# A change to a kernel

A Trainium2 kernel in raw Bass. Each change is traced through the code before it is run; then its result is given, and at the end why.

## The inputs

From the reference program:

~~~python
kernel_name = 'mk_seq_preln_d1_jaxref_r8_28c167'
~~~

The reference program's inputs, by name, type and shape:

~~~text
L0_attn_hidden_states: float32 [4, 1024, 256]
L0_attn_in_proj_w: float32 [768, 256]
L0_attn_dt_proj_w: float32 [256, 128]
L0_attn_dt_proj_b: float32 [256]
L0_attn_A_log: float32 [256, 32]
L0_attn_D_param: float32 [256]
L0_attn_out_proj_w: float32 [256, 256]
L0_attn_gate_w: float32 [704, 256]
L0_attn_up_w: float32 [704, 256]
L0_attn_down_w: float32 [256, 704]
L0_attn_norm1_w: float32 [256]
L0_attn_norm2_w: float32 [256]
L0_ffn_W1: float32 [1024, 256]
L0_ffn_W2: float32 [256, 1024]
L0_ffn_W3: float32 [1024, 256]
~~~

## The kernel

This version passes the check below. Parts that the changes do not touch are left out, as marked.

~~~python
from contextlib import ExitStack
import concourse.bass as bass
from concourse import mybir
F32 = mybir.dt.float32
F32R = mybir.dt.float32r
ALU = mybir.AluOpType
ACT = mybir.ActivationFunctionType
P = 128
D = 256
KD = D // P
SEQ = 1024
T = 512
SUB = T // P
TILES = 4 * SEQ // T
NS = 32
GH = 4
UH = 32
U = 2 * UH
FF = 704
GB = 5
H = 1024
HB = H // P
EPS = 1e-5
LAST = TILES - 1
def unit_channel(u):
    j = u % UH
    return 8 * (j % 4) + j // 4
PRE = {"uT", "dtr", "xb", "dtp0", "dtp1", "c0"}
MID = {"z", "c1"}
WIDE = 1.8
PLAN = ([("z", 0, 2, 1.2)]
        + [("uT", k, 4, .3) for k in range(2)]
        + [("c1", 0, 2, 1.2)]
        + [("out", k, 4, .43) for k in range(2)]
        + [("dtr", 0, 2, WIDE), ("xb", 0, 2, WIDE)]
        + [("hT", k, 4, .11) for k in range(2)]
        + [s for f in range(GB) for s in (("gate", f, 2, .86), ("up", f, 2, .86))] + [("gate", GB, 2, .86)]
        + [("down", k, 12, .43) for k in range(2)]
        + [("z", 1, 2, WIDE), ("c0", 0, 2, WIDE)]
        + [("xT", k, 4, .11) for k in range(2)]
        + [s for f in range(HB) for s in (("w1", f, 2, .86), ("w3", f, 2, .86))
           + ((("dtp0", 0, 1, .86),) if f == 1 else ())]
        + [("dtp1", 0, 1, .86)]
        + [("w2", k, 16, .43) for k in range(2)])
GAP = 5
AFTER = {("uT", 0): (None, 2), ("out", 0): (None, 4), ("hT", 0): (("out", 1), GAP), ("xT", 0): (("down", 1), GAP)}
RING = 3
FIRST_SLOT, LAST_SLOT = 0, 62
X_SLOT = 58
XL_SLOT = 4
SUM_COST = .9
# ... lines 52 to 69 left out
STEPS, ENDS = next(placed for placed in (place_steps(r / 100) for r in range(120, 300)) if placed)
USES = len(PLAN) + (-len(PLAN)) % RING
BANK = {step[:2]: q % RING for q, step in enumerate(PLAN)}
def build(nc, x, in_w, dt_w, dt_b, a_log, d_par, out_w, gu_w, down_w, n1, n2, w1, w3, w2, ident, pick, ysel, had, out):
    with ExitStack() as ctx:
        def sb(name, shape, dt=F32):
            return ctx.enter_context(nc.sbuf_tensor(name, shape, dt))
        def bank(name):
            return ctx.enter_context(nc.psum_tensor(name, [P, T], F32))
        def sem(name):
            return ctx.enter_context(nc.semaphore(name))
# ... lines 81 to 85 left out
        w1_s = sb("w1_s", [P, KD, H])
        w3_s = sb("w3_s", [P, KD, H])
        w2_s = sb("w2_s", [P, HB, D])
        ident_s = sb("ident_s", [P, P])
        pick_s = sb("pick_s", [P, 64 * NS], F32R)
        ysel_s = sb("ysel_s", [P, 60])
        an_s = sb("an_s", [P, U])
        par_s = sb("par_s", [P, 8])
        half_s = sb("half_s", [P, 8])
        kdt = sb("kdt", [P, 2, 2, T], F32R)
        kdx = sb("kdx", [P, 2, 2, T], F32R)
        b_s = sb("b_s", [P, 2, T])
        c_s = sb("c_s", [P, 2, T])
        xr_s = sb("xr_s", [P, 2, 2, T])
        zs_s = sb("zs_s", [P, 2, T])
        bt_s = sb("bt_s", [P, 4, T])
        h_s = sb("h_s", [P, 4, T])
        hc_s = sb("hc_s", [P, 8, T])
        carry = sb("carry", [P, U])
        yz_s = sb("yz_s", [P, 2, T])
        tok = sb("tok", [P, SUB, D])
        uT_s = sb("uT_s", [P, 2, KD, T])
        kept = sb("kept", [P, 2, 2, SUB])
        dtr_s = sb("dtr_s", [P, T])
        xb_s = sb("xb_s", [P, T])
        sp_e = sb("sp_e", [P, T])
        sp_l = sb("sp_l", [P, T])
        sp_r = sb("sp_r", [P, T])
        sp_w = sb("sp_w", [P, T])
# ... lines 115 to 129 left out
        sq = sb("sq", [P, SUB])
        p_dt = [bank(f"p_dt{k}") for k in range(2)]
# ... lines 132 to 138 left out
        w_in, w_gu, w_out, w_an, w_zero, w_pick, w_had, w_w2, w_w2c = (
            sem(f"w_{n}") for n in ("in", "gu", "out", "an", "zero", "pick", "had", "w2", "w2c"))
        pe_dt, pe_dx, pe_y = sem("pe_dt"), sem("pe_dx"), sem("pe_y")
        mm = {s: sem(f"mm_{s}") for s in ("uT", "dtr", "xb", "dtp", "z", "c0", "c1", "out", "hT", "gate", "up", "down", "xT",
                                         "w1", "w3", "w2")}
        a_dA, a_u, a_uT, a_xl, a_dtr, a_xb = (sem(f"a_{n}") for n in ("dA", "u", "uT", "xl", "dtr", "xb"))
        a_c = [sem(f"a_c{h}") for h in range(2)]
        a_abs, a_rel, a_e, a_l, a_dth, a_dxh, a_zt = (sem(f"a_{n}") for n in
                                                     ("abs", "rel", "e", "l", "dth", "dxh", "zt"))
        a_sq, a_hn, a_hT, a_gt, a_xn, a_xT, a_ft, a_car = (sem(f"a_{n}") for n in
                                                          ("sq", "hn", "hT", "gt", "xn", "xT", "ft", "car"))
        v_bt, v_sc, v_st, v_mv, v_ve, v_zs, v_w, v_ln, v_c, v_dtl, v_dxl, v_kept = (sem(f"v_{n}") for n in
                                                               ("bt", "sc", "st", "mv", "ve", "zs", "w", "ln", "c", "dtl", "dxl", "kept"))
        v_yf, v_yz, v_h, v_ms, v_ga, v_mh, v_x1, v_st2, v_mv2, v_ve2 = (
            sem(f"v_{n}") for n in ("yf", "yz", "h", "ms", "ga", "mh", "x1", "st2", "mv2", "ve2"))
        v_fa, v_hd, v_o = sem("v_fa"), sem("v_hd"), sem("v_o")
        g_rr, g_rr2 = sem("g_rr"), sem("g_rr2")
        g_hc, g_r, g_r2, g_r3, g_s, g_dt, g_dx, g_hx = (sem(f"g_{n}") for n in
                                                            ("hc", "r", "r2", "r3", "s", "dt", "dx", "hx"))
        x_t = x.rearrange("b s d -> (b s) d")
        out_t = out.rearrange("b s d -> (b s) d")
        def rows(dram, t):
            return dram[bass.ds(t * T, T), :].rearrange("(s p) d -> p s d", p=P)
        def bodies(eng, body):
            body(-1, 1, True, False, False)
            body(0, 0, True, True, False)
            body(1, 1, True, True, True)
            with eng.Fori(1, LAST // 2) as pair:
                body(pair * 2, 0, True, True, True)
                body(pair * 2 + 1, 1, True, True, True)
            body(LAST - 1, 0, True, True, True)
            body(LAST, 1, False, True, True)
            body(LAST + 1, 0, False, False, True)
        def known(i):
            return isinstance(i, int)
        def from_tile(i, least):
            return not known(i) or i >= least
        block = ctx.enter_context(nc.Block())
        @block.sync
        def _(sp):
            sp.dma_start(par_s[:, 0:2], n1).then_inc(l_w["a"], 16)
            sp.dma_start(par_s[:, 2:4], n2).then_inc(l_w["a"], 16)
            sp.dma_start(par_s[:, 4:6], dt_b).then_inc(l_w["a"], 16)
            sp.dma_start(par_s[:, 6:8], d_par).then_inc(l_w["a"], 16)
            sp.dma_start(in_s[:, :, :, :], in_w).then_inc(l_w["b"], 16)
            sp.dma_start(ident_s[:, :], ident).then_inc(l_w["c"], 16)
            sp.dma_start(dtw_s[:, :, :], dt_w).then_inc(l_w["c"], 16)
            sp.dma_start(an_s[:, :], a_log).then_inc(l_w["c"], 16)
            sp.dma_start(hd_s[:, 0:4, :].rearrange("p a b -> p (a b)"), pick).then_inc(l_w["c"], 16)
            sp.dma_start(ysel_s[:, :], ysel).then_inc(l_w["c"], 16)
            sp.dma_start(tok[:, :, :], rows(x_t, 0)).then_inc(l_x, 16)
            def body(i, par, pre, units, post):
                nt = i + 1
                if known(i) and i == -1:
                    sp.dma_start(had_s, had).then_inc(l_w["d"], 16)
                    sp.wait_ge(w_pick, 1)
                    sp.dma_start(hd_s[:, 0:4, :].rearrange("p a (b d) -> p (a b) d", d=D), w2).then_inc(l_w["d"], 16)
                    sp.dma_start(out_s[:, :, :], out_w).then_inc(l_w["e"], 16)
                    sp.dma_start(gu_s[:, :, :, :], gu_w).then_inc(l_w["e"], 16)
                    sp.dma_start(down_s[:, 0:GB, :], down_w[:, 0:GB, :]).then_inc(l_w["e"], 16)
                    sp.dma_start(down_s[0:64, GB, :], down_w[0:64, GB, :]).then_inc(l_w["e"], 16)
                    sp.dma_start(w1_s[:, :, :], w1).then_inc(l_w["e"], 16)
                    sp.dma_start(w3_s[:, :, :], w3).then_inc(l_w["e"], 16)
                if post:
                    if from_tile(i - 1, 1):
                        sp.wait_ge(l_out, (i - 1) * 16)
                    sp.dma_start(xo[:, :, :], rows(x_t, i - 1)).then_inc(l_xo, 16)
                if pre:
                    sp.wait_ge(a_xb, nt + 1)
                    for h in range(2):
                        for g in range(GH):
                            sp.dma_start(xr_s[g:P:GH, 1 - par, h, :], xb_s[NS * h:NS * h + NS, :])\
                              .then_inc(l_xrep, 16)
                    for h in range(2):
                        if h == 1 and (not known(i) or nt < LAST):
                            sp.dma_start(tok[:, :, :], rows(x_t, nt + 1)).then_inc(l_x, 16)
                        if units:
                            sp.wait_ge(v_bt, i * U + UH * (h + 1))
                        for g in range(GH):
                            sp.dma_start(b_s[NS * g:NS * g + NS, h, :], xb_s[64 + NS * h:96 + NS * h, :])\
                              .then_inc(l_b[h], 16)
                        sp.wait_ge(a_dth, nt * 2 + h + 1)
                        sp.wait_ge(v_dtl, nt * 2 + h + 1)
                        sp.wait_ge(a_dxh, nt * 2 + h + 1)
                        sp.wait_ge(v_dxl, nt * 2 + h + 1)
                        if units:
                            sp.wait_ge(pe_dt, i * U + UH * (h + 1))
                        for k, st in ((kdt, st_dt), (kdx, st_dx)):
                            for part in range(2):
                                for q in range(2):
                                    sp.dma_start(k[64 * part:64 * part + 64, h, q, :].bitcast(F32),
                                                 st[64 * q:64 * q + 64, part, :].bitcast(F32)).then_inc(l_k[h], 16)
            bodies(sp, body)
            sp.wait_ge(l_out, 16 * TILES)
        @block.tensor
        def _(pe):
# ... lines 235 to 238 left out
            def done(stage, k, tile):
                s, per = freed[stage]
                k = {"dtp1": 1}.get(stage, k)
                if (stage, k) == ("gate", GB):
                    s = v_mh
                pe.wait_ge(s, tile * per + k + 1)
            def tile_of(stage, i):
                return i + 1 if stage in PRE else i if stage in MID else i - 1
            def bank_free(q, i, on):
# ... lines 248 to 258 left out
                if from_tile(i, 2):
                    stage = [PLAN[p] for p in uses if PLAN[p][0] not in PRE | MID][-1][0]
                    s, per = freed[stage]
                    pe.wait_ge(s, (i - 1) * per)
            def spread(i, u):
                h, p = u // UH, unit_channel(u)
                n = i * U + u
                sel = pick_s[:, P * (p % 16):P * (p % 16) + P]
                if u % UH == 0:
                    pe.wait_ge(l_k[h], (i + 1) * 128)
                if u >= 2 or from_tile(i, 1):
                    pe.wait_ge(v_bt, n - 1)
                nc.tensor.matmul(p_dx[u % 2][:, :], sel, kdx[:, h, p // 16, :], start=True, stop=True)\
                    .then_inc(pe_dx, 1)
                if u >= 2 or from_tile(i, 1):
                    pe.wait_ge(v_sc, n - 1)
                nc.tensor.matmul(p_dt[u % 2][:, :], sel, kdt[:, h, p // 16, :], start=True, stop=True)\
                    .then_inc(pe_dt, 1)
            def sum_states(i, m):
                pe.wait_ge(g_hc, i * U + 4 * m + 4)
                if m % 8 == 0 and (m or from_tile(i, 1)):
                    pe.wait_ge(v_yf, i * 2 + m // 8)
                for j in range(4):
                    u = 4 * m + j
                    row = unit_channel(u) % 8
                    last = nc.tensor.matmul(p_y[32 * j:32 * j + 32, :], ysel_s[:, 28 - 4 * row:60 - 4 * row],
                                            hc_s[:, u % 8, :], start=(m % 8 == 0), stop=(m % 8 == 7))
                last.then_inc(pe_y, 1)
            def dense(q, j, i, par, on):
                stage, k, n, _ = PLAN[q]
                t = tile_of(stage, i)
                ps = ring[q % RING]
                if j == 0:
                    bank_free(q, i, on)
                if stage in ("uT", "hT", "xT"):
                    src, ready = {"uT": (a_u, 1), "hT": (a_hn, 1), "xT": (a_xn, 1)}[stage]
                    if j == 0:
                        pe.wait_ge(src, t + 1)
                    ins = nc.tensor.transpose(ps[:, P * j:P * j + P], tok[:, j, P * k:P * k + P], ident_s[:, :])
                elif stage in ("dtr", "xb", "c0", "c1", "z"):
                    blk = {"dtr": 0, "xb": 1, "c0": 2, "c1": 3, "z": 4}[stage] + k
                    pe.wait_ge(a_uT, t * 2 + j + 1)
                    u_par = 1 - par if stage in PRE else par
                    ins = nc.tensor.matmul(ps[:, :], in_s[:, j, blk, :], uT_s[:, u_par, j, :],
                                           start=(j == 0), stop=(j == 1))
                elif stage in ("dtp0", "dtp1"):
                    pe.wait_ge(a_dtr, t + 1)
                    ins = nc.tensor.matmul(ps[:, :], dtw_s[:, int(stage[3]), :], dtr_s[:, :], start=True, stop=True)
                elif stage == "out":
                    s, c = 2 * k + j // 2, j % 2
                    if j == 0:
                        pe.wait_ge(v_yz, t * 2 + 2)
                    ins = nc.tensor.matmul(ps[:, D * (j // 2):D * (j // 2) + D], yz_s[:, c, P * s:P * s + P],
                                           out_s[:, c, :], start=(c == 0), stop=(c == 1))
                elif stage in ("gate", "up"):
                    blk = 2 * k + (stage == "up")
                    pe.wait_ge(a_hT, t * 2 + j + 1)
                    ins = nc.tensor.matmul(ps[:, :], gu_s[:, j, blk, :], nT[:, j, :], start=(j == 0), stop=(j == 1))
                elif stage == "down":
                    s, f = 2 * k + j // 6, j % 6
                    if k == 0:
                        pe.wait_ge(v_mh, t * 6 + f + 1)
                    src = m5_s[:, P * s:P * s + P] if f == GB else hd_s[:, f, P * s:P * s + P]
                    ins = nc.tensor.matmul(ps[:, D * (j // 6):D * (j // 6) + D], src, down_s[:, f, :],
                                           start=(f == 0), stop=(f == GB))
                elif stage in ("w1", "w3"):
                    w = w1_s if stage == "w1" else w3_s
                    pe.wait_ge(a_xT, t * 2 + j + 1)
                    ins = nc.tensor.matmul(ps[:, :], w[:, j, P * k:P * k + P], nT[:, j, :],
                                           start=(j == 0), stop=(j == 1))
                else:
                    s, f = 2 * k + j // 8, j % 8
                    if k == 0:
                        pe.wait_ge(v_hd, t * 8 + f + 1)
                    ins = nc.tensor.matmul(ps[:, D * (j // 8):D * (j // 8) + D], hd_s[:, f, P * s:P * s + P],
                                           w2_s[:, f, :], start=(f == 0), stop=(f == HB - 1))
                if j == n - 1:
                    ins.then_inc(mm[stage[:3] if stage[:3] == "dtp" else stage], 1)
            def transform_w2():
                pe.wait_ge(w_had, 6)
                pe.wait_ge(a_c[0], 1)
                pe.wait_ge(a_rel, 2)
                for k in range(4):
                    ps = ring[k] if k < RING else p_y
                    nc.tensor.matmul(ps[:, :], had_s, hd_s[:, 4 + k, :], start=True, stop=True).then_inc(w_w2, 1)
            def body(i, par, pre, units, post):
                def on(stage):
                    return pre if stage in PRE else units if stage in MID else post
                for u in range(U):
                    if known(i) and i == -1 and u == ENDS["dtp1", 0] + 1:
                        transform_w2()
                    if known(i) and i == 0 and u == 0:
                        pe.wait_ge(w_w2c, 4)
                        pe.wait_ge(w_out, 2)
                        pe.wait_ge(w_gu, 2)
                        pe.wait_ge(w_zero, 3)
                    if (units if u + 2 < U else pre):
                        spread(i + (u + 2) // U, (u + 2) % U)
                    if u == 2 and post:
                        sum_states(i - 1, 15)
                    if units and u >= 6 and (u - 6) % 4 == 0:
                        sum_states(i, (u - 6) // 4)
                    for q, j in STEPS.get(u, []):
                        if on(PLAN[q][0]):
                            dense(q, j, i, par, on)
            pe.wait_ge(w_pick, 1)
            pe.wait_ge(w_in, 2)
            pe.wait_ge(l_w["c"], 80)
            bodies(pe, body)
        @block.scalar
        def _(act):
            A = nc.scalar.activation
            act.wait_ge(l_w["a"], 64)
            act.wait_ge(l_w["b"], 16)
            for k in range(KD):
                A(in_s[:, k, :, :], in_s[:, k, :, :], ACT.Copy, scale=par_s[:, k:k + 1]).then_inc(w_in, 1)
            act.wait_ge(l_w["c"], 80)
            A(an_s[:, :], an_s[:, :], ACT.Exp).then_inc(w_an, 1)
            act.wait_ge(w_an, 1)
            A(an_s[:, :], an_s[:, :], ACT.Copy, scale=-1.0).then_inc(w_an, 1)
            act.wait_ge(w_an, 2)
            def scale_weights():
                act.wait_ge(l_w["e"], 96)
                act.wait_ge(w_zero, 3)
                A(out_s[:, :, :], out_s[:, :, :], ACT.Copy, scale=0.5).then_inc(w_out, 1)
                A(down_s[:, :, :], down_s[:, :, :], ACT.Copy, scale=0.5).then_inc(w_out, 1)
                for k in range(KD):
                    A(gu_s[:, k, :, :], gu_s[:, k, :, :], ACT.Copy, scale=par_s[:, 2 + k:3 + k]).then_inc(w_gu, 1)
            def keep_w2():
                for k in range(4):
                    act.wait_ge(w_w2, k + 1)
                    src = (ring[k] if k < RING else p_y)[:, :].rearrange("p (b d) -> p b d", d=D)
                    A(w2_s[:, 2 * k:2 * k + 2, :], src, ACT.Copy).then_inc(w_w2c, 1)
            def decay(i, u):
                act.wait_ge(pe_dt, i * U + u + 1)
                c = UH * (u // UH) + unit_channel(u)
                A(p_dt[u % 2][:, :], p_dt[u % 2][:, :], ACT.Exp, scale=an_s[:, c:c + 1]).then_inc(a_dA, 1)
            def keep_states(i, u):
                act.wait_ge(v_sc, i * U + u + 2)
                A(carry[:, u:u + 2], h_s[:, u % 4:u % 4 + 2, T - 1], ACT.Copy).then_inc(a_car, 1)
            def normalise(dst, src, scale, bias, signal):
                for s in range(SUB):
                    if bias is None:
                        ins = A(dst[:, s, :], src[:, s, :], ACT.Copy, scale=scale[:, s:s + 1])
                    else:
                        ins = A(dst[:, s, :], src[:, s, :], ACT.Identity, scale=scale[:, s:s + 1],
                                bias=bias[:, s:s + 1])
                ins.then_inc(signal, 1)
            def softplus(t, u, h):
                s0 = ENDS[f"dtp{h}", 0]
                m = t * 2 + h
                if u == s0 + 1:
                    act.wait_ge(mm["dtp"], m + 1)
                    if h or from_tile(t, 1):
                        act.wait_ge(v_c, m)
                        act.wait_ge(g_dt, m)
                    v = ring[BANK[f"dtp{h}", 0]][:, :]
                    A(sp_e[:, :], v, ACT.Abs, bias=par_s[:, 4 + h:5 + h]).then_inc(a_abs, 1)
                    A(sp_r[:, :], v, ACT.Relu, bias=par_s[:, 4 + h:5 + h]).then_inc(a_rel, 1)
                    act.wait_ge(a_abs, m + 1)
                    A(sp_e[:, :], sp_e[:, :], ACT.Exp, scale=-1.0).then_inc(a_e, 1)
                if u == s0 + 3:
                    act.wait_ge(v_w, m + 1)
                    if h or from_tile(t, 1):
                        act.wait_ge(v_dtl, m)
                    A(sp_l[:, :], sp_w[:, :], ACT.Ln).then_inc(a_l, 1)
                if u == s0 + 8:
                    if h:
                        act.wait_ge(l_k[0], (t + 1) * 128)
                    elif from_tile(t, 1):
                        act.wait_ge(l_k[1], t * 128)
                    act.wait_ge(g_dt, m + 1)
                    A(st_dt[:, 0, :], sp_l[:, :], ACT.Copy).then_inc(a_dth, 1)
                    act.wait_ge(g_dx, m + 1)
                    A(st_dx[:, 0, :], sp_w[:, :], ACT.Copy).then_inc(a_dxh, 1)
            def body(i, par, pre, units, post):
                nt, pt, other = i + 1, i - 1, 1 - par
                for u in range(U):
                    if known(i) and i == -1 and u == ENDS["dtp0", 0] + 5:
                        scale_weights()
                    if known(i) and i == -1 and u == ENDS["dtp1", 0] + 5:
                        keep_w2()
                    if (units if u + 1 < U else pre):
                        decay(i + (u + 1) // U, (u + 1) % U)
                    if units and par == 0 and u >= 2 and u % 2 == 0:
                        keep_states(i, u - 2)
                    if units:
                        for k in range(2):
                            if u == ENDS["z", k] + 1:
                                act.wait_ge(mm["z"], i * 2 + k + 1)
                                if from_tile(i, 1):
                                    act.wait_ge(v_yz, i * 2 - 1 + k)
                                A(zs_s[:, k, :], ring[BANK["z", k]][:, :], ACT.Tanh, scale=0.5).then_inc(a_zt, 1)
                        if u == ENDS["c1", 0] + 1:
                            act.wait_ge(mm["c1"], i + 1)
                            if from_tile(i, 1):
                                act.wait_ge(g_hc, i * U)
                            A(c_s[:, 1, :], ring[BANK["c1", 0]][:, :], ACT.Copy).then_inc(a_c[1], 1)
                    if pre:
                        if u == 0:
                            act.wait_ge(g_r, nt + 1)
                            normalise(tok, tok, rs[:, 0, SUB:], mb[:, 0, SUB:], a_u)
                        for k in range(2):
                            if u == ENDS["uT", k] + 1:
                                act.wait_ge(mm["uT"], nt * 2 + k + 1)
                                if from_tile(i, 1):
                                    act.wait_ge(mm["z"], i * 2)
                                A(uT_s[:, other, k, :], ring[BANK["uT", k]][:, :], ACT.Copy).then_inc(a_uT, 1)
                        if u == ENDS["c0", 0] + 1:
                            act.wait_ge(mm["c0"], nt + 1)
                            if units:
                                act.wait_ge(g_hc, i * U + UH)
                            A(c_s[:, 0, :], ring[BANK["c0", 0]][:, :], ACT.Copy).then_inc(a_c[0], 1)
                        if u == ENDS["dtr", 0] + 1:
                            act.wait_ge(mm["dtr"], nt + 1)
                            if from_tile(nt, 1):
                                act.wait_ge(mm["dtp"], nt * 2)
                            A(dtr_s[:, :], ring[BANK["dtr", 0]][:, :], ACT.Copy).then_inc(a_dtr, 1)
                        if u == ENDS["xb", 0] + 1:
                            act.wait_ge(mm["xb"], nt + 1)
                            if from_tile(nt, 1):
                                act.wait_ge(l_xrep, nt * 128)
                                act.wait_ge(l_b[0], nt * 64)
                                act.wait_ge(l_b[1], nt * 64)
                            A(xb_s[:, :], ring[BANK["xb", 0]][:, :], ACT.Copy).then_inc(a_xb, 1)
                        for h in range(2):
                            softplus(nt, u, h)
# ... lines 486 to 502 left out
                    if post:
                        if u == ENDS["out", 1] + 3:
                            act.wait_ge(g_r2, pt + 1)
                            if pre:
                                act.wait_ge(mm["uT"], nt * 2 + 2)
                            normalise(tok, res, rs[:, 1, :], None, a_hn)
                        for k in range(2):
                            if u == ENDS["hT", k] + 1:
                                act.wait_ge(mm["hT"], pt * 2 + k + 1)
                                if from_tile(pt, 1):
                                    act.wait_ge(mm["w3"], pt * HB)
                                A(nT[:, k, :], ring[BANK["hT", k]][:, :], ACT.Copy).then_inc(a_hT, 1)
                            if u == ENDS["xT", k] + 1:
                                act.wait_ge(mm["xT"], pt * 2 + k + 1)
                                act.wait_ge(mm["gate"], (pt + 1) * (GB + 1))
                                A(nT[:, k, :], ring[BANK["xT", k]][:, :], ACT.Copy).then_inc(a_xT, 1)
                        for f in range(GB + 1):
                            if u == ENDS["gate", f] + 1:
                                act.wait_ge(mm["gate"], pt * (GB + 1) + f + 1)
                                if f >= 2:
                                    act.wait_ge(v_mh, pt * (GB + 1) + f - 1)
# ... lines 524 to 526 left out
                                A(th_s[0:n, f % 2, :], ring[BANK["gate", f]][0:n, :], ACT.Tanh, scale=0.5)\
                                    .then_inc(a_gt, 1)
                        if u == ENDS["down", 1] + 2:
                            act.wait_ge(g_r3, pt + 1)
                            act.wait_ge(mm["hT"], pt * 2 + 2)
                            normalise(tok, res, rs[:, 2, :], mb[:, 1, :], a_xn)
                        for f in range(HB):
                            if u == ENDS["w1", f] + 1:
                                act.wait_ge(mm["w1"], pt * HB + f + 1)
                                if f >= 2:
                                    act.wait_ge(v_hd, pt * HB + f - 1)
                                else:
                                    act.wait_ge(v_mh, (pt + 1) * (GB + 1))
                                A(th_s[:, f % 2, :], ring[BANK["w1", f]][:, :], ACT.Tanh, scale=0.5)\
                                    .then_inc(a_ft, 1)
                if units and par == 0:
                    keep_states(i, U - 2)
            bodies(act, body)
        @block.vector
        def _(dve):
            V = nc.vector
            V.memset(half_s[:, :], -0.5).then_inc(w_zero, 1)
            V.memset(m5_s[:, :], 0.0).then_inc(w_zero, 1)
            V.memset(down_s[64:P, GB, :], 0.0).then_inc(w_zero, 1)
            dve.wait_ge(w_zero, 3)
            dve.wait_ge(l_w["c"], 80)
            V.tensor_copy(pick_s[:, :], hd_s[:, 0:4, :].rearrange("p a b -> p (a b)")).then_inc(w_pick, 1)
            def butterflies():
                dve.wait_ge(l_w["d"], 32)
                for n, d in enumerate((4, 2, 1)):
                    if n:
                        dve.wait_ge(w_had, 2 * n)
                    a, b = (0, 4) if n % 2 == 0 else (4, 0)
                    src, dst = (hd_s[:, o:o + 4, :].rearrange("p a (b c) -> p (a b c)", c=D)
                                .rearrange("p (o two e) -> p o two e", two=2, e=d * D) for o in (a, b))
                    V.tensor_tensor(dst[:, :, 0, :], src[:, :, 0, :], src[:, :, 1, :], ALU.add).then_inc(w_had, 1)
                    V.tensor_tensor(dst[:, :, 1, :], src[:, :, 0, :], src[:, :, 1, :], ALU.subtract)\
                        .then_inc(w_had, 1)
            def drive(i, u):
                h = u // UH
                n = i * U + u
                if u % UH == 0:
                    dve.wait_ge(l_b[h], (i + 1) * 64)
                dve.wait_ge(pe_dx, n + 1)
                if u >= 4 or from_tile(i, 1):
                    dve.wait_ge(v_sc, n - 3)
                V.tensor_tensor(bt_s[:, u % 4, :], p_dx[u % 2][:, :], b_s[:, h, :], ALU.mult)\
                    .then_inc(v_bt, 1)
            def scan(i, par, u):
                n = i * U + u
                dve.wait_ge(a_dA, n + 1)
                dve.wait_ge(v_bt, n + 1)
                if u >= 4 or from_tile(i, 1):
                    dve.wait_ge(g_hc, n - 3)
                if par == 0 and u >= 4:
                    dve.wait_ge(a_car, i * (UH // 2) + (u - 4) // 2 + 1)
                if par:
                    dve.wait_ge(a_car, (i - 1) * (UH // 2) + max(u // 2 + 1, UH if u < 4 else 0))
                V.tensor_tensor_scan(h_s[:, u % 4, :], p_dt[u % 2][:, :], bt_s[:, u % 4, :],
                                     carry[:, u:u + 1] if par else 0.0, ALU.mult, ALU.add).then_inc(v_sc, 1)
            def gate_y(t, par, h):
                m = t * 2 + h
                dve.wait_ge(pe_y, t * (U // 4) + 8 * h + 8)
                if from_tile(t, 1):
                    dve.wait_ge(mm["out"], t * 2)
                V.scalar_tensor_tensor(out=yz_s[:, h, :], in0=xr_s[:, par, h, :], scalar=par_s[:, 6 + h:7 + h],
                                       in1=p_y[:, :], op0=ALU.mult, op1=ALU.add).then_inc(v_yf, 1)
            def gate_z(t, par, h):
                dve.wait_ge(v_yf, t * 2 + h + 1)
                dve.wait_ge(v_zs, t * 2 + h + 1)
                V.tensor_tensor(yz_s[:, h, :], yz_s[:, h, :], zs_s[:, h, :], ALU.mult).then_inc(v_yz, 1)
            def x_stats(t, s):
                if s == 0:
                    dve.wait_ge(l_x, (t + 1) * 16)
                if from_tile(t, 1):
                    dve.wait_ge(v_ve, t)
                for k in (s, s + 1):
                    V.bn_stats(bn[:, 0, k, :], tok[:, k, :]).then_inc(v_st, 1)
            def x_moments(t):
                dve.wait_ge(v_st, t * 4 + 4)
                V.tensor_copy(nm[:, 1, 4:5], half_s[:, 0:1])
                for s in range(SUB):
                    V.bn_aggr(mv[:, 0, s, :], bn[:, 0, s, :]).then_inc(v_mv, 1)
                dve.wait_ge(v_mv, t * 4 + 4)
                if from_tile(t, 1):
                    dve.wait_ge(g_r, t)
                V.tensor_scalar(ve[:, 0, 0:SUB], mv[:, 0, :, 1], EPS, None, ALU.add)
                V.tensor_scalar(ve[:, 0, SUB:], mv[:, 0, :, 1], 1.0 + EPS, EPS * EPS, ALU.mult, ALU.add)
                V.tensor_scalar(nm[:, 0, 0:SUB], mv[:, 0, :, 0], -1.0, None, ALU.mult)
                V.tensor_scalar(nm[:, 0, SUB:], mv[:, 0, :, 0], -1.0, None, ALU.mult).then_inc(v_ve, 1)
            def body(i, par, pre, units, post):
                nt, pt, other = i + 1, i - 1, 1 - par
                for u in range(U):
# ... lines 620 to 677 left out
                    if post:
                        for k in range(2):
                            two = slice(2 * k, 2 * k + 2)
                            def view(stage):
                                return ring[BANK[stage, k]][:, :].rearrange("p (s d) -> p s d", d=D)
# ... lines 683 to 717 left out
                        for f in range(GB + 1):
                            m = pt * (GB + 1) + f
                            n = 64 if f == GB else P
                            if u == ENDS["gate", f] + 2:
                                dve.wait_ge(a_gt, m + 1)
                                V.scalar_tensor_tensor(out=th_s[0:n, f % 2, :], in0=th_s[0:n, f % 2, :], scalar=1.0,
                                                       in1=ring[BANK["gate", f]][0:n, :], op0=ALU.add, op1=ALU.mult)\
                                    .then_inc(v_ga, 1)
                            if u == (ENDS["up", f] + 2 if f < GB else ENDS["gate", f] + 2):
                                dve.wait_ge(v_ga, m + 1)
                                if f < GB:
                                    dve.wait_ge(mm["up"], pt * GB + f + 1)
                                if from_tile(pt, 1):
                                    dve.wait_ge(mm["w2"], pt * 2)
                                    dve.wait_ge(mm["down"], pt * 2)
                                up = ring[BANK["gate", f]][64:P, :] if f == GB else ring[BANK["up", f]][:, :]
                                V.tensor_tensor(m5_s[0:64, :] if f == GB else hd_s[:, f, :], th_s[0:n, f % 2, :], up,
                                                ALU.mult).then_inc(v_mh, 1)
                        for f in range(HB):
                            m = pt * HB + f
                            if u == min(ENDS["w1", f] + 2, U - 1):
                                dve.wait_ge(a_ft, m + 1)
                                V.scalar_tensor_tensor(out=th_s[:, f % 2, :], in0=th_s[:, f % 2, :], scalar=1.0,
                                                       in1=ring[BANK["w1", f]][:, :], op0=ALU.add, op1=ALU.mult)\
                                    .then_inc(v_fa, 1)
                            if u == min(ENDS["w3", f] + 2, U - 1):
                                dve.wait_ge(v_fa, m + 1)
                                dve.wait_ge(mm["w3"], m + 1)
                                dve.wait_ge(mm["down"], pt * 2 + 2)
                                V.tensor_tensor(hd_s[:, f, :], th_s[:, f % 2, :], ring[BANK["w3", f]][:, :],
                                                ALU.mult).then_inc(v_hd, 1)
            x_stats(0, 0)
            x_stats(0, 2)
            x_moments(0)
            bodies(dve, body)
        @block.gpsimd
        def _(pool):
            G = nc.gpsimd
            pool.wait_ge(w_zero, 3)
            def x_norm(t):
                pool.wait_ge(v_ve, t + 1)
                if from_tile(t, 1):
                    pool.wait_ge(v_kept, t)
                    pool.wait_ge(a_u, t)
                G.tensor_tensor(rs[:, 0, :], ve[:, 0, :], half_s[:, :], ALU.pow).then_inc(g_rr, 1)
                pool.wait_ge(g_rr, t + 1)
                G.tensor_tensor(mb[:, 0, :], nm[:, 0, :], rs[:, 0, :], ALU.mult).then_inc(g_r, 1)
            def body(i, par, pre, units, post):
                nt, pt, other = i + 1, i - 1, 1 - par
                for u in range(U):
                    if units:
                        h = u // UH
                        pool.wait_ge(v_sc, i * U + u + 1)
                        if u % UH == 0:
                            pool.wait_ge(a_c[h], i + 1)
                        if u >= 8 or from_tile(i, 1):
                            pool.wait_ge(pe_y, i * (U // 4) + u // 4 - 1)
                        G.tensor_tensor(hc_s[:, u % 8, :], h_s[:, u % 4, :], c_s[:, h, :], ALU.mult)\
                            .then_inc(g_hc, 1)
                    if pre:
                        if u == X_SLOT + 3 and (not known(i) or nt < LAST):
                            x_norm(nt + 1)
                        for h in range(2):
                            s0, m = ENDS[f"dtp{h}", 0], nt * 2 + h
                            if u == s0 + 4:
                                pool.wait_ge(v_c, m + 1)
                                G.tensor_tensor(sp_l[:, :], sp_l[:, :], sp_w[:, :], ALU.subtract).then_inc(g_s, 1)
                            if u == s0 + 5:
                                pool.wait_ge(a_rel, m + 1)
                                pool.wait_ge(g_s, m + 1)
                                G.tensor_tensor(sp_l[:, :], sp_l[:, :], sp_r[:, :], ALU.add).then_inc(g_dt, 1)
                            if u == s0 + 7:
                                pool.wait_ge(g_dt, m + 1)
                                pool.wait_ge(l_xrep, (nt + 1) * 128)
                                G.tensor_tensor(sp_w[:, :], sp_l[:, :], xr_s[:, other, h, :], ALU.mult)\
                                    .then_inc(g_dx, 1)
                    if post:
                        if u == ENDS["out", 1] + 2:
                            pool.wait_ge(v_ms, pt + 1)
                            if from_tile(pt, 1):
                                pool.wait_ge(a_hn, pt)
                            G.tensor_tensor(rs[:, 1, 0:SUB], ve[:, 1, 0:SUB], half_s[:, 0:SUB], ALU.pow)\
                                .then_inc(g_r2, 1)
                        for k in range(2):
                            if u == ENDS["out", 1] + 12 + 3 * k:
                                pool.wait_ge(a_hn, pt + 1)
                                pool.wait_ge(l_xo, (pt + 1) * 16)
                                two = slice(2 * k, 2 * k + 2)
                                G.tensor_tensor(res[:, two, :], res[:, two, :], xo[:, two, :], ALU.add)\
                                    .then_inc(g_hx, 1)
                        if u == ENDS["down", 1] + 1:
                            pool.wait_ge(v_ve2, pt + 1)
                            if from_tile(pt, 1):
                                pool.wait_ge(a_xn, pt)
                            G.tensor_tensor(rs[:, 2, 0:SUB], ve[:, 2, 0:SUB], half_s[:, 0:SUB], ALU.pow)\
                                .then_inc(g_rr2, 1)
# ... lines 814 to 821 left out
def kernel(**inputs):
# ... lines 823 to 825 left out
    def arr(name):
        return np.asarray(inputs["L0_" + name])
    def blocks(w, cols):
        return w.reshape(-1, P, cols).transpose(1, 0, 2)
# ... lines 830 to 862 left out
    for name, a in data.items():
        arrays[f"in_{name}"] = np.ascontiguousarray(a)
        args[name] = nc.dram_tensor(f"in_{name}", a.shape, F32, kind="ExternalInput").ap()
    args["out"] = nc.dram_tensor("out_0", (4, SEQ, D), F32, kind="ExternalOutput").ap()
# ... lines 867 to 870 left out
~~~

## The check

Each version is built for the chip and then run in the instruction-level simulator with its race detector on. The run must end, and the outputs must be finite and agree with the reference within bounds. A version can fail by a data race, a semaphore race, a deadlock, NaN or inf, wrong values, a read of memory that it has not written, or a refusal by the build. The simulator fills memory that was never written with NaN and refuses most reads of bytes that still belong to an earlier tile.

## Change 1, to the kernel above

~~~diff
--- before.py
+++ after.py
@@ -28,11 +28,11 @@
 PRE = {"uT", "dtr", "xb", "dtp0", "dtp1", "c0"}
 MID = {"z", "c1"}
 WIDE = 1.8
-PLAN = ([("z", 0, 2, 1.2)]
-        + [("uT", k, 4, .3) for k in range(2)]
-        + [("c1", 0, 2, 1.2)]
+PLAN = ([("c1", 0, 2, 1.2)]
+        + [("uT", k, 4, .2) for k in range(2)]
+        + [("dtr", 0, 2, 1.2)]
         + [("out", k, 4, .43) for k in range(2)]
-        + [("dtr", 0, 2, WIDE), ("xb", 0, 2, WIDE)]
+        + [("z", 0, 2, WIDE), ("xb", 0, 2, WIDE)]
         + [("hT", k, 4, .11) for k in range(2)]
         + [s for f in range(GB) for s in (("gate", f, 2, .86), ("up", f, 2, .86))] + [("gate", GB, 2, .86)]
         + [("down", k, 12, .43) for k in range(2)]
@@ -99,10 +99,8 @@
         xr_s = sb("xr_s", [P, 2, 2, T])
         zs_s = sb("zs_s", [P, 2, T])
         bt_s = sb("bt_s", [P, 4, T])
-        h_s = sb("h_s", [P, 4, T])
-        hc_s = sb("hc_s", [P, 8, T])
+        h_s = sb("h_s", [P, 8, T])
         carry = sb("carry", [P, U])
-        yz_s = sb("yz_s", [P, 2, T])
         tok = sb("tok", [P, SUB, D])
         uT_s = sb("uT_s", [P, 2, KD, T])
         kept = sb("kept", [P, 2, 2, SUB])
@@ -145,14 +143,14 @@
         a_c = [sem(f"a_c{h}") for h in range(2)]
         a_abs, a_rel, a_e, a_l, a_dth, a_dxh, a_zt = (sem(f"a_{n}") for n in
                                                      ("abs", "rel", "e", "l", "dth", "dxh", "zt"))
-        a_sq, a_hn, a_hT, a_gt, a_xn, a_xT, a_ft, a_car = (sem(f"a_{n}") for n in
-                                                          ("sq", "hn", "hT", "gt", "xn", "xT", "ft", "car"))
+        a_sq, a_hn, a_hT, a_gt, a_xn, a_xT, a_ft = (sem(f"a_{n}") for n in
+                                                          ("sq", "hn", "hT", "gt", "xn", "xT", "ft"))
         v_bt, v_sc, v_st, v_mv, v_ve, v_zs, v_w, v_ln, v_c, v_dtl, v_dxl, v_kept = (sem(f"v_{n}") for n in
                                                                ("bt", "sc", "st", "mv", "ve", "zs", "w", "ln", "c", "dtl", "dxl", "kept"))
         v_yf, v_yz, v_h, v_ms, v_ga, v_mh, v_x1, v_st2, v_mv2, v_ve2 = (
             sem(f"v_{n}") for n in ("yf", "yz", "h", "ms", "ga", "mh", "x1", "st2", "mv2", "ve2"))
         v_fa, v_hd, v_o = sem("v_fa"), sem("v_hd"), sem("v_o")
-        g_rr, g_rr2 = sem("g_rr"), sem("g_rr2")
+        g_rr, g_rr2, g_car = sem("g_rr"), sem("g_rr2"), sem("g_car")
         g_hc, g_r, g_r2, g_r3, g_s, g_dt, g_dx, g_hx = (sem(f"g_{n}") for n in
                                                             ("hc", "r", "r2", "r3", "s", "dt", "dx", "hx"))
         x_t = x.rearrange("b s d -> (b s) d")
@@ -282,7 +280,7 @@
                     u = 4 * m + j
                     row = unit_channel(u) % 8
                     last = nc.tensor.matmul(p_y[32 * j:32 * j + 32, :], ysel_s[:, 28 - 4 * row:60 - 4 * row],
-                                            hc_s[:, u % 8, :], start=(m % 8 == 0), stop=(m % 8 == 7))
+                                            h_s[:, u % 8, :], start=(m % 8 == 0), stop=(m % 8 == 7))
                 last.then_inc(pe_y, 1)
             def dense(q, j, i, par, on):
                 stage, k, n, _ = PLAN[q]
@@ -308,7 +306,7 @@
                     s, c = 2 * k + j // 2, j % 2
                     if j == 0:
                         pe.wait_ge(v_yz, t * 2 + 2)
-                    ins = nc.tensor.matmul(ps[:, D * (j // 2):D * (j // 2) + D], yz_s[:, c, P * s:P * s + P],
+                    ins = nc.tensor.matmul(ps[:, D * (j // 2):D * (j // 2) + D], zs_s[:, c, P * s:P * s + P],
                                            out_s[:, c, :], start=(c == 0), stop=(c == 1))
                 elif stage in ("gate", "up"):
                     blk = 2 * k + (stage == "up")
@@ -393,9 +391,6 @@
                 act.wait_ge(pe_dt, i * U + u + 1)
                 c = UH * (u // UH) + unit_channel(u)
                 A(p_dt[u % 2][:, :], p_dt[u % 2][:, :], ACT.Exp, scale=an_s[:, c:c + 1]).then_inc(a_dA, 1)
-            def keep_states(i, u):
-                act.wait_ge(v_sc, i * U + u + 2)
-                A(carry[:, u:u + 2], h_s[:, u % 4:u % 4 + 2, T - 1], ACT.Copy).then_inc(a_car, 1)
             def normalise(dst, src, scale, bias, signal):
                 for s in range(SUB):
                     if bias is None:
@@ -412,6 +407,8 @@
                     if h or from_tile(t, 1):
                         act.wait_ge(v_c, m)
                         act.wait_ge(g_dt, m)
+                        if h == 0:
+                            act.wait_ge(v_yz, m - 1)
                     v = ring[BANK[f"dtp{h}", 0]][:, :]
                     A(sp_e[:, :], v, ACT.Abs, bias=par_s[:, 4 + h:5 + h]).then_inc(a_abs, 1)
                     A(sp_r[:, :], v, ACT.Relu, bias=par_s[:, 4 + h:5 + h]).then_inc(a_rel, 1)
@@ -440,14 +437,12 @@
                         keep_w2()
                     if (units if u + 1 < U else pre):
                         decay(i + (u + 1) // U, (u + 1) % U)
-                    if units and par == 0 and u >= 2 and u % 2 == 0:
-                        keep_states(i, u - 2)
                     if units:
                         for k in range(2):
                             if u == ENDS["z", k] + 1:
                                 act.wait_ge(mm["z"], i * 2 + k + 1)
                                 if from_tile(i, 1):
-                                    act.wait_ge(v_yz, i * 2 - 1 + k)
+                                    act.wait_ge(mm["out"], i * 2)
                                 A(zs_s[:, k, :], ring[BANK["z", k]][:, :], ACT.Tanh, scale=0.5).then_inc(a_zt, 1)
                         if u == ENDS["c1", 0] + 1:
                             act.wait_ge(mm["c1"], i + 1)
@@ -539,8 +534,6 @@
                                     act.wait_ge(v_mh, (pt + 1) * (GB + 1))
                                 A(th_s[:, f % 2, :], ring[BANK["w1", f]][:, :], ACT.Tanh, scale=0.5)\
                                     .then_inc(a_ft, 1)
-                if units and par == 0:
-                    keep_states(i, U - 2)
             bodies(act, body)
         @block.vector
         def _(dve):
@@ -576,25 +569,22 @@
                 n = i * U + u
                 dve.wait_ge(a_dA, n + 1)
                 dve.wait_ge(v_bt, n + 1)
-                if u >= 4 or from_tile(i, 1):
-                    dve.wait_ge(g_hc, n - 3)
-                if par == 0 and u >= 4:
-                    dve.wait_ge(a_car, i * (UH // 2) + (u - 4) // 2 + 1)
+                if u >= 8 or from_tile(i, 1):
+                    dve.wait_ge(pe_y, i * (U // 4) + u // 4 - 1)
                 if par:
-                    dve.wait_ge(a_car, (i - 1) * (UH // 2) + max(u // 2 + 1, UH if u < 4 else 0))
-                V.tensor_tensor_scan(h_s[:, u % 4, :], p_dt[u % 2][:, :], bt_s[:, u % 4, :],
+                    dve.wait_ge(g_car, (i - 1) * (U // 2) + u + 1)
+                V.tensor_tensor_scan(h_s[:, u % 8, :], p_dt[u % 2][:, :], bt_s[:, u % 4, :],
                                      carry[:, u:u + 1] if par else 0.0, ALU.mult, ALU.add).then_inc(v_sc, 1)
             def gate_y(t, par, h):
                 m = t * 2 + h
                 dve.wait_ge(pe_y, t * (U // 4) + 8 * h + 8)
-                if from_tile(t, 1):
-                    dve.wait_ge(mm["out"], t * 2)
-                V.scalar_tensor_tensor(out=yz_s[:, h, :], in0=xr_s[:, par, h, :], scalar=par_s[:, 6 + h:7 + h],
+                dve.wait_ge(g_dt, min(t + 1 + h, TILES) * 2 if known(t) else (t + 1 + h) * 2)
+                V.scalar_tensor_tensor(out=sp_r[:, :], in0=xr_s[:, par, h, :], scalar=par_s[:, 6 + h:7 + h],
                                        in1=p_y[:, :], op0=ALU.mult, op1=ALU.add).then_inc(v_yf, 1)
             def gate_z(t, par, h):
                 dve.wait_ge(v_yf, t * 2 + h + 1)
                 dve.wait_ge(v_zs, t * 2 + h + 1)
-                V.tensor_tensor(yz_s[:, h, :], yz_s[:, h, :], zs_s[:, h, :], ALU.mult).then_inc(v_yz, 1)
+                V.tensor_tensor(zs_s[:, h, :], sp_r[:, :], zs_s[:, h, :], ALU.mult).then_inc(v_yz, 1)
             def x_stats(t, s):
                 if s == 0:
                     dve.wait_ge(l_x, (t + 1) * 16)
@@ -770,9 +760,9 @@
                         pool.wait_ge(v_sc, i * U + u + 1)
                         if u % UH == 0:
                             pool.wait_ge(a_c[h], i + 1)
-                        if u >= 8 or from_tile(i, 1):
-                            pool.wait_ge(pe_y, i * (U // 4) + u // 4 - 1)
-                        G.tensor_tensor(hc_s[:, u % 8, :], h_s[:, u % 4, :], c_s[:, h, :], ALU.mult)\
+                        if par == 0:
+                            G.tensor_copy(carry[:, u:u + 1], h_s[:, u % 8, T - 1:T]).then_inc(g_car, 1)
+                        G.tensor_tensor(h_s[:, u % 8, :], h_s[:, u % 8, :], c_s[:, h, :], ALU.mult)\
                             .then_inc(g_hc, 1)
                     if pre:
                         if u == X_SLOT + 3 and (not known(i) or nt < LAST):
~~~

### Trace

1. Diff, in order.
- PLAN: "c1" moves to q=0, "dtr" to q=3, "z" 0 to q=6; uT cost .3 becomes .2. STEPS, ENDS and BANK follow.
- Buffers: h_s has 8 slots instead of 4; hc_s and yz_s go.
- Semaphores: a_car goes, g_car comes.
- sum_states reads h_s; "out" reads zs_s.
- keep_states and its calls on the scalar queue go.
- softplus h==0 gains a wait on v_yz; the "z" Tanh waits on mm["out"].
- scan waits on pe_y and g_car instead of g_hc and a_car.
- gate_y writes sp_r after a g_dt wait; gate_z writes zs_s.
- Pool copies carry and multiplies h_s in place; its pe_y wait goes.

2. Space. A slot is T*4 = 2048 bytes per partition. h_s grows 8192; hc_s frees 16384 and yz_s 4096. The total shrinks by 12288, and the semaphore count is unchanged. PLAN keeps its 47 entries, so USES stays 48.

3. Slot reuse in h_s. The scan of unit u overwrites slot u % 8, last read by PE for unit u-8, group u//4-2. The wait `pe_y, i * (U // 4) + u // 4 - 1` is that group's count. Tile 0, u=8: value 1, group 0. Tile 1, u=0: 16-1=15, group 14, which holds units 56..59 in slots 0..3. Tile 1, u=4: 16, group 15. u=63 in tile 7: 112+14=126, group 13 of that tile, units 52..55, slot 7. PE waited on g_hc for these units, so the Pool product also lies behind pe_y. The removed g_hc and a_car waits are covered.

4. Can the scan then wait for a sum that PE cannot reach? PE at slot 4m+6 issues spread(4m+8), which needs `v_sc, n - 1`, that is, scan 4m+6. Scan 4m+6 needs group m-1, issued at slot 4m+2. Scan 4m+8 needs group m, issued at slot 4m+6 itself after that spread. At a tile's start, group 15 is issued at slot 2 after spread(4), which needs only scan 2; scan 4 is the first to need it. No cycle.

5. Carry. g_car rises 64 per even tile. For tile 1, u=0: (0)*32+1 = 1; u=63: 64. Tile 3, u=0: 2*32+1 = 65, the first copy of tile 2. Tile 7, u=63: 6*32+64 = 256, four even tiles. One queue increments it. The rewrite of carry in tile 2 is behind Pool's `v_sc` wait for tile 2, hence behind the scan of tile 1. Both closed.

6. The Pool pair: the copy reads `h_s[:, u % 8, T - 1:T]`, then the multiply overwrites that slot with no wait between. Is the read ordered before the write? The Trainium skill's GPSIMD page says that consecutive Pool instructions are no barrier between the cores, but a core starts N+1 only after its share of N. Both instructions have the same 128 partitions, so each core reads and overwrites only its own 16. The copy precedes the write on each core. The multiply does not read carry, so no stale read arises. Operands are SBUF fp32, legal for Pool, and the in-place patterns are identical.

7. sp_r as scratch. Its other users are the Relu and Pool's add, which gives g_dt. gate_y(t,0) waits for (t+1)*2: for t=0, 2, both halves of tile 0 consumed. The next Relu is softplus(1,0), m=2, waiting v_yz >= 1, gate_z(0,0). gate_y(0,1) waits for 4, both halves of tile 1; the next Relu, softplus(2,0), m=4, waits v_yz >= 3, which includes gate_z(0,1) and gate_z(1,0). For t=7: min gives 16 for both h, all eight tiles. t=6, h=1: 16, reached in body 6. softplus h=1 follows h=0 with no gate between, since gate_y(t,1) needs its g_dt. The ordering is complete in both directions.

8. Does gate_z(t,1)'s read of sp_r precede gate_y(t+1,0)'s write on the same queue? gate_y(t+1,0) needs sums through group 7 of tile t+1, therefore many scans issued on the vector queue with completed v_sc after it; and "out" of tile t needs that v_yz. The exact slots of the calls are in left-out lines.

9. Could the new act wait deadlock? softplus(i+1,0) sits at slot ENDS["dtp0"]+1 and needs gate_z(i,0), which needs sum 7, issued on PE at slot 34. By slot s the act queue has issued decay up to s+1. Costs before and including dtp0 come to about 63 of 98, plus sums, over 62 slots: dtp0 ends near slot 40. That is past slot 34 with room for the gates. place_steps and the gate slots are left out, so this is an estimate. dtp1 must end by slot 55 for `u == s0 + 8` to occur; about 14 units of w2 cost plus sums follow it, around 7 or 8 slots before slot 62, roughly 54. Only .8 of cost changed, ahead of it.

10. zs_s as the "out" operand. Tanh for tile i waits mm["out"] >= 2i, all "out" stages through tile i-1. On PE "out" (q=4,5) now precedes "z" (q=6), so the wait is met. With the old order z 0 came first and would have blocked; the PLAN move closes this. gate_z reads zs_s after v_zs and writes the same addresses; PE waits `v_yz, t * 2 + 2`. z 1 of tile i comes much later than "out", and gate_z(i,1) in the next tile waits v_zs 2i+2.

11. Moved stages. c1 at q=0 reads uT_s[par], ready since the previous body; its evacuation waits g_hc i*64, the previous tile's products, with no dependence on later PE work. uT overwrites uT_s of tile i-1 after mm["z"] >= 2i; z 1 is the last reader in PE order, after c1, so all readers are covered. dtr at q=3 waits a_uT, copied by act at ENDS["uT"]+1: act needs there only decay(e+2), whose spread PE issued at slot e. dtr_s is rewritten after mm["dtp"] nt*2. bank_free is partly left out; it works from PLAN positions.

12. Tile -1: only PRE stages run; each ring bank is evacuated by act, and transform_w2 still waits a_c[0] and a_rel 2, behind which a_dtr and a_xb lie on the same queue. Tile 0 slot 0 waits w_w2c 4 before c1 takes bank 0.

13. Weighing. No printed line leaves an access unordered or a wait unreachable. The riskiest new access is sp_r shared by softplus and the gates; it is closed by `dve.wait_ge(g_dt, ...)` on one side and `act.wait_ge(v_yz, m - 1)` on the other. Residual doubt lies in the unprinted slot placement and in the Pool pair of step 6. The forecast is that the version passes.

Verdict before the run: it passes the check (chance of passing: 75 in 100).

### Result

The version failed with a data race.

~~~text
RaceCondition: Single-core race (core 0)
WRITE(h_s) without proper synchronization with prior op READ(h_s) which is Pool instruction #16, but this WRITE is only synchronized with Pool instructions through #14.
Prior Instruction I-11396 :  PL TensorCopy wait:S[a_c0]>=1 out=[dt.float32@carry_set:[[64, 128], [1, 1]]] in=[dt.float32@h_s_set+511:[[4096, 128], [1, 1]]]  update:S[g_car]++1
Current Instruction I-11397 :  PL TensorTensor out=[dt.float32@h_s_set:[[4096, 128], [1, 512]]] in=[dt.float32@h_s_set:[[4096, 128], [1, 512]], dt.float32@c_s_set:[[1024, 128], [1, 512]]] op=AluOpType.mult  update:S[g_hc]++1
Prior Instruction Traceback:
  File
~~~

## Trying a fix

The message puts Pool's TensorCopy, the prior READ of `h_s` and Pool instruction #16, against the following TensorTensor, whose WRITE covers all 512 columns of slot 0. That WRITE is ordered only behind Pool instructions through #14. The change added both lines: the copy takes column `T - 1` (offset 511), then the product overwrites the slot in place. The copy's wait on `a_c0` and the update of `g_car` order nothing between them, and queue order does not replace a wait. A repair has to hold the product until this copy completes. Even tile i begins after i/2 even tiles of U copies, so unit u's copy brings `g_car` to i * (U // 2) + u + 1. Swapping the lines would copy the product instead of the state. The printed `sp_r` and `zs_s` reuses have their own waits.

~~~diff
--- before.py
+++ after.py
@@ -763,4 +763,5 @@
                         if par == 0:
                             G.tensor_copy(carry[:, u:u + 1], h_s[:, u % 8, T - 1:T]).then_inc(g_car, 1)
+                            pool.wait_ge(g_car, i * (U // 2) + u + 1)
                         G.tensor_tensor(h_s[:, u % 8, :], h_s[:, u % 8, :], c_s[:, h, :], ALU.mult)\
                             .then_inc(g_hc, 1)
~~~

The wait puts the copy's read before the in-place write, and the completed product then carries that order through `g_hc` and `pe_y` to the slot's next scan. Its target is reached by the copy just issued: 1 at tile 0, 256 at tile 6, unit 63, so it cannot block forever. No buffer or semaphore is added. The remaining risk is a second fault behind this early one, in `sp_r`, `zs_s` or the moved stages, whose slots rest partly on left-out lines. Chance of passing: 80 in 100.

The patched version passed the check.

The run confirms that, for this check, Pool's product has to wait for the copy into `carry`, and it shows no second fault behind the first. It says nothing of a chip, where the patched version was not run. The patch cures the fault and gives up only the overlap of copy and product in even tiles. "The printed `sp_r` and `zs_s` reuses have their own waits" is too wide: `gate_y` waits on no `v_yz`; its order after the `gate_z` before it comes through its waits on `pe_y` and `g_dt`, and in part rests on gate slots in left-out lines.

## Why change 1 failed

The rule comes from the message: for this race detector, issue order on Pool alone does not order a compute instruction's write after an earlier compute instruction's read.

On a chip harm looks unlikely: the GPSIMD skill page has each core start the next instruction after finishing its share, and both operands span 128 partitions from the same start, so one core does both. That was not run.

The original kernel filled `carry` from the scalar queue and wrote the product to `hc_s`, so Pool never wrote `h_s`.

The trace in hindsight. Step 6 went wrong. It asked the right question, quoted the pair and noted "with no wait between", then closed it: "The copy precedes the write on each core." That argues about the cores; it assumed without checking that the race detector credits the same order. The printed code pointed the other way: Pool waits on its own results in `pool.wait_ge(g_rr, t + 1)`, `pool.wait_ge(g_s, m + 1)` and `pool.wait_ge(g_dt, m + 1)`, all three between Pool operations over all 128 partitions, though there the later one reads the earlier one's result. The Vector queue does the same with `dve.wait_ge(v_yf, ...)` in gate_z.

Step 13's "No printed line leaves an access unordered" falls with it, and its choice of `sp_r` as the riskiest access was the wrong place. The recounts hold: 12288 bytes freed, 47 PLAN entries, 63 of 98 in cost, and the `g_dt` and `v_yz` values of step 7. The slot estimates of step 9 remain estimates, but the patched version has the same PLAN and passed.

To carry over. When a change makes a Pool compute instruction overwrite bytes that an earlier Pool compute instruction reads, check that a wait or an explicit drain orders the overwrite after that read, the wait being either on the read's own increment or on one that comes only after the read has completed; an argument that each core runs its shares in order does not satisfy this race detector.
